# A change to a kernel

A Trainium2 kernel in raw Bass. Each change is traced through the code before it is run; then its result is given, and at the end why.

## The inputs

From the reference program:

~~~python
kernel_name = 'mk_gnn_preln_d4_gnn_r8_3b8757'
~~~

The reference program's inputs, by name, type and shape:

~~~text
x: float32 [12500, 32]
src: int32 [400000]
dst: int32 [400000]
edge_attr_3: float32 [400000, 3]
edge_attr_32: float32 [400000, 32]
edge_attr_5: float32 [400000, 5]
edge_weight1: float32 [400000, 1]
L1_gnn_Wq: float32 [32, 32]
L1_gnn_Wk: float32 [32, 32]
L1_gnn_Wv: float32 [32, 32]
L1_gnn_Wo: float32 [32, 32]
L2_gnn_W: float32 [32, 32]
L3_gnn_W: float32 [6, 8, 8]
~~~

## The kernel

This version passes the check below. Parts that the changes do not touch are left out, as marked.

~~~python
from contextlib import ExitStack
import math
import numpy as np
import concourse.bass as bass
from concourse import mybir
F32 = mybir.dt.float32
# ... lines 7 to 12 stand in the diff
P = 128
D = 32
G = 4
J = 25
CH = D * J
RING = 5
LAYERS = 4
PT = 14
# ... lines 21 to 29 stand in the diff
M_COL, Z_COL = D, D + D // 2
LAYER3_TERMS = [(0, 0), (0, 1)] + [(c, i) for c in (1, 2, 3) for i in (2, 3, 4)] + [(c, 5) for c in range(4, 9)]
def gnn_kernel(nc, x_in, src_c, src_pe, dst_c, dst_w, pattern_c, sh_c, wq, wk, wv, wo, w2, w3,
               c_ones, c_tri, c_group, c_iota, c_half, c_sel, c_expand, c_coupling, c_target, out):
    KT = x_in.shape[1]
    NCH = src_c.shape[0]
    TURNS = NCH // RING
    PIECES = KT // PT
    N_PAD = KT * P
    GE = NCH * CH
    E = G * GE
# ... lines 41 to 47 stand in the diff
    key_rows = nc.dram_tensor("key_rows", [NCH + 2, PE_MAX * P], I16, kind="Internal").ap()
    sums = nc.dram_tensor("sums", [E, D], F32, kind="Internal").ap()
    attn = nc.dram_tensor("attn", [E, 2 * D], F32, kind="Internal").ap()
    q_chunks = q_edges[0:E, :].rearrange("(c p j) f -> c p (j f)", p=P, j=J)
    sums_chunks = sums.rearrange("(c p j) f -> c p (j f)", p=P, j=J)
    attn_chunks = attn.rearrange("(c p j) f -> c p (j f)", p=P, j=J)
    with ExitStack() as ctx:
        def sb(name, shape, dt=F32):
            return ctx.enter_context(nc.sbuf_tensor(name, shape, dt))
        def sem(name):
            return ctx.enter_context(nc.semaphore(name))
# ... lines 59 to 65 stand in the diff
        part_mean = sb("part_mean", [P, 4, KT])
        part_bias = sb("part_bias", [P, 4, KT])
        counts = sb("counts", [P, KT])
        border = sb("border", [P, 3, 2 * D])
        ln = sb("ln", [P, 4, PT])
        aw = sb("aw", [P, 6, PT])
        idx = sb("idx", [P, RING, J], I32)
        first_idx = sb("first_idx", [G, 1], I32)
        first_q = sb("first_q", [G, D])
        rows = sb("rows", [P, RING, CH])
        edge_in = sb("edge_in", [P, RING, CH])
# ... lines 77 to 107 stand in the diff
        sel = sb("sel", [P, SH, P], BF16)
        staged = [0]
        def stage(parts, *shape):
            n = int(np.prod(shape))
            at, staged[0] = staged[0], staged[0] + n
            flat = node_rows[0:parts, at:at + n]
            return flat if len(shape) == 1 else flat.rearrange("p (a b) -> p a b", b=shape[1])
        sel_f = stage(P, SH * P)
# ... lines 116 to 124 left out
        t_sum = stage(P, SH, D)
        t_tmp = stage(P, D)
        early = work[:, 2:10, :].rearrange("p a c -> p (a c)")[:, 0:8 * KEYS].rearrange("p (a k) -> p a k", a=4)
        src_i, src_f = [early[:, k, :].bitcast(I32) for k in (0, 1)], [early[:, k, :] for k in (2, 3)]
        key_i16 = stage(P, -(-KEYS // 2)).bitcast(I16)[:, 0:KEYS]
        bd_q = sb("bd_q", [P, P])
        bd_vo = sb("bd_vo", [P, P])
        bd_w2 = sb("bd_w2", [P, P])
# ... lines 133 to 139 stand in the diff
        zeros_ready, q_zeroed = sem("zeros_ready"), sem("q_zeroed")
        idx_loaded, dwin_loaded, edge_loaded = sems("idx_loaded"), sems("dwin_loaded"), sems("edge_loaded")
        dst_loaded = sems("dst_loaded")
# ... lines 143 to 161 stand in the diff
        border_loaded = sem("border_loaded")
        prep_lhs, prep_ps = sem("prep_lhs"), sem("prep_ps")
        var_ready, std_ready = sem("var_ready"), sem("std_ready")
        part_in, part_exp = sem("part_in"), sem("part_exp")
        mix_in, mix_ps, mix_out = sem("mix_in"), sem("mix_ps"), sem("mix_out")
        x_ready, x_stored = sem("x_ready"), sem("x_stored")
        block = ctx.enter_context(nc.Block())
        def use(l, t):
            return t + (l * TURNS + 1)
        def gathers(l, t, after=1):
            each = 16 * (J - PE_COLS[l])
            return t * each + (after * each + (16 * TURNS * (J - PE_COLS[l - 2]) if l >= 2 else 0))
        tile_base = [sum((NCH + 1) * PE_COLS[k] for k in range(l)) for l in range(LAYERS)]
        one_hot_base = [tile_base[l] + sum(TILE_BUFS[0:l]) for l in range(LAYERS)]
        def tile_no(base, l, t, i):
            return base[l] + i if t is None else t * (RING * PE_COLS[l]) + (base[l] + i)
        def keys_use(l, t, chunk):
            n = l * (TURNS + (1 if chunk % RING < 2 else 0)) + chunk // RING + 1
            return n if t is None else t + n
        def chunk_no(l, t, r):
            return t * RING + (l * NCH + r + 1)
        mix_count = {0: 0, 1: PIECES, 2: 2 * PIECES}
        @block.sync
        def _(sp):
            sp.dma_start(xs[:, :, :], x_in).then_inc(x_loaded, 16)
            sp.dma_start(src_i[0], src_pe).then_inc(consts_loaded, 16)
            for tile, const in ((ones, c_ones), (tri, c_tri), (group_ones, c_group), (iota, c_iota), (half, c_half),
# ... lines 189 to 199 left out
            sp.dma_start(first_idx[:, :], dst_c[0, 0:P:D, 0:1], allow_slow_non_contiguous=True).then_inc(first_loaded, 16)
            def store_h(n):
# ... lines 202 to 208 stand in the diff
            sp.dma_start(key_rows.rearrange("c k -> (c k)").rearrange("(p n) -> p n", p=P), key_i16).then_inc(keys_stored, 16)
            def load_keys(l, t, chunk):
                n = PE_COLS[l] * P
                c = bass.ds(chunk if t is None else t * RING + chunk, 1)
                sp.dma_start(keys[:, chunk % RING, 0:n], key_rows[c, PE_MAX * P - n:PE_MAX * P].broadcast_to([P, n]))\
                    .then_inc(keys_loaded[chunk % RING], 16)
            for l in range(LAYERS):
                if l == 0:
                    sp.wait_ge(keys_stored, 16)
                else:
                    sp.wait_ge(one_hot_made, one_hot_base[l])
# ... lines 220 to 224 left out
                with sp.Fori(0, TURNS) as t:
                    for r in range(RING):
# ... lines 227 to 230 left out
                        for g in range(G):
                            sp.dma_start(dwin[D * g:D * g + D, r, :],
                                         dst_w[c, g, :].broadcast_to([D, CH + 1])).then_inc(dwin_loaded[r], 16)
                        if l == 0:
# ... lines 235 to 237 left out
                            sp.dma_start(dst_t[:, r, :], dst_c[c].rearrange("o p j -> (o p) j")).then_inc(dst_loaded[r], 16)
                        if l == 1:
                            sp.wait_ge(first_stored, 16)
                            sp.wait_ge(edge_used[r], t)
                            sp.dma_start(edge_in[:, r, :], q_chunks[c].rearrange("o p c -> (o p) c")).then_inc(edge_loaded[r], 16)
                        if l == 3:
                            sp.wait_ge(edge_used[r], t + TURNS)
                            sp.dma_start(edge_in[:, r, 0:J * SH], sh_c[c].rearrange("o p c -> (o p) c")).then_inc(edge_loaded[r], 16)
                        sp.wait_ge(one_hot_made, tile_no(one_hot_base, l, t, max(r - 2, 0) * PE_COLS[l]))
                        load_keys(l, t, r + 2)
                if l == 3:
                    sp.wait_ge(edge_used[0], 2 * TURNS)
                    sp.dma_start(edge_in[:, 0, 0:J * SH], sh_c[NCH]).then_inc(edge_loaded[0], 16)
# ... lines 251 to 258 left out
                for q in range(PIECES):
                    if l < LAYERS - 1:
                        store_h((l + 1) * PIECES + q)
                    if l == 0:
                        sp.wait_ge(q_ready, q + 1)
                        sp.dma_start(q_table[q * PT * P:(q + 1) * PT * P, :].rearrange("(k p) f -> p k f", p=P),
                                     node_rows[:, q * PC:(q + 1) * PC].rearrange("p (k f) -> p k f", f=D)).then_inc(q_stored, 16)
                    if l == LAYERS - 1:
                        sp.wait_ge(x_ready, q + 1)
                        sp.dma_start(out[:, q * PT:(q + 1) * PT, :], xs[:, q * PT:(q + 1) * PT, :]).then_inc(x_stored, 16)
            sp.wait_ge(x_stored, 16 * PIECES)
        @block.gpsimd
        def _(pool):
            for l in range(LAYERS):
                if l == 1:
                    pool.wait_ge(q_zeroed, 16 * TURNS)
                    for q in range(PIECES):
                        pool.wait_ge(q_ready, q + 1)
                        for k in range(q * PT, (q + 1) * PT):
                            nc.gpsimd.indirect_dma_start(
                                out=q_edges[:, :], out_offset=bass.IndirectOffsetOnAxis(ap=begin_row[:, k:k + 1], axis=0),
                                in_=node_rows[:, k * D:(k + 1) * D], in_offset=None).then_inc(q_scattered, 16)
# ... lines 281 to 283 left out
                        out=first_q[:, :], out_offset=None, in_=q_table[:, :],
                        in_offset=bass.IndirectOffsetOnAxis(ap=first_idx[:, :], axis=0)).then_inc(first_gathered, 16)
# ... lines 286 to 292 stand in the diff
                        pool.wait_ge(idx_loaded[r], use(l, t) * 16)
                        pool.sem_inc(chunk_begun, 1)
                        for j in range(J - PE_COLS[l]):
# ... lines 296 to 303 left out
                for k in range(KT):
                    nc.gpsimd.indirect_dma_start(
                        out=node_rows[:, k * width:(k + 1) * width], out_offset=None, in_=table[:, :],
                        in_offset=bass.IndirectOffsetOnAxis(ap=end_row[:, k:k + 1], axis=0)).then_inc(node_gathered[k // PT], 16)
        @block.scalar
        def _(act):
            def std(n):
                act.wait_ge(var_ready, n + 1)
                nc.scalar.activation(ln[:, 2, :], ln[:, 1, :], ACT.Sqrt, bias=eps[:, :], scale=1.0 / D).then_inc(std_ready, 1)
            def mix_copy(n, scale):
                act.wait_ge(mix_ps, n + 1)
                nc.scalar.activation(nT[:, 1, :], node_ps[:, 0:PC], ACT.Copy, scale=scale).then_inc(mix_out, 1)
            def store(l, t, r, chunks, width):
# ... lines 317 to 333 stand in the diff
                    act.wait_ge(keep_ready[r], use(1, t))
# ... lines 335 to 360 stand in the diff
        @block.tensor
        def _(pe):
            pe.wait_ge(prep_lhs, 1)
            nc.tensor.matmul(acc[:, 0, 0:D], w_t_wide[:, 0, :], w_t[:, 1, :], start=True, stop=True)
            nc.tensor.matmul(acc[:, 0, D:2 * D], w_t_wide[:, 1, :], w_in[:, 3, :], start=True, stop=True)
# ... lines 366 to 379 stand in the diff
                for i in range(PE_COLS[l]):
                    gather_tile(l, None, i)
            def gather_next(l, t, r, which):
                for q in which:
                    gather_tile(l, t, (r + 1) * PE_COLS[l] + q)
            pe.wait_ge(prep_lhs, 2)
            gather_first(0)
            with pe.Fori(0, TURNS) as t:
                for r in range(RING):
# ... lines 389 to 391 left out
                    for j in range(J):
                        last = nc.tensor.matmul(acc[:, 0, 0:KT], one_hot_lo[:, j, :], one_hot_hi[:, j, :],
                                                start=(j == 0), stop=(j == J - 1))
                    last.then_inc(counts_ready, 1)
# ... lines 396 to 402 stand in the diff
            for q in range(PIECES):
                mix(q, bd_q)
            gather_first(1)
            with pe.Fori(0, TURNS) as t:
                for r in range(RING):
# ... lines 408 to 410 left out
                    for a in range(2):
                        last = nc.tensor.matmul(acc[:, a, 0:HALF], group_ones[:, :], prod[:, a * HALF:(a + 1) * HALF],
                                                start=True, stop=True)
                    last.then_inc(score_ready, 1)
                    gather_next(1, t, r, range(1, PE_COLS[1]))
# ... lines 416 to 423 left out
            def spread(t, r, n):
                pe.wait_ge(weighted_ready[n % 3], t * (6 * RING) + (6 * r + n // 3))
                if n == 0:
                    pe.wait_ge(shT_ready, chunk_no(0, t, r))
# ... lines 428 to 430 left out
            def couple(t, r, n):
# ... lines 432 to 434 left out
                nc.tensor.matmul(acc[:, n % 2, 0:HALF], bd_t[:, n // 2, :], weighted[n % 3][:, 0:HALF],
                                 start=(n // 2 == 0), stop=(n // 2 == SH - 1)).then_inc(weighted_used[n % 3], 1)
# ... lines 437 to 447 left out
        def _(v):
            steps = [0]
            def link(ins):
                steps[0] += 1
                ins.then_inc(step, 1)
                v.wait_ge(step, steps[0])
            def by_edge(ap):
                return ap.rearrange("p (i j) -> p j i", j=J)
            def pairs(ap):
                return ap.rearrange("p a (n b) -> p a n b", b=2)
# ... lines 458 to 460 left out
            link(nc.vector.memset(qT, 0.0))
            nc.vector.memset(carry[:, :], 0.0).then_inc(zeros_ready, 1)
            nc.vector.memset(eps[:, :], LN_EPS)
# ... lines 464 to 471 stand in the diff
                sq = nt[:, 1, :].rearrange("p (k f) -> p k f", f=D)
                link(nc.vector.reduce_sum(ln[:, 0, :], x, axis=AX_X))
                link(nc.vector.tensor_scalar(ln[:, 0, :], ln[:, 0, :], -1.0 / D, None, ALU.mult))
                link(nc.vector.tensor_tensor(xc, x, spread_over(ln[:, 0, :], D), ALU.add))
                link(nc.vector.tensor_tensor(sq, xc, xc, ALU.mult))
# ... lines 477 to 495 stand in the diff
            link(nc.vector.tensor_scalar(src_f[1], src_f[0], 1.0 / H0, 0.5 / H0 - 0.5, ALU.mult, ALU.add))
# ... lines 497 to 501 left out
            link(nc.vector.tensor_scalar(src_i[1], src_i[0], P - 1, None, ALU.bitwise_and))
# ... lines 503 to 516 stand in the diff
                n = PE_COLS[l]
                at = chunk * PE_MAX + PE_MAX - n
                of = h0_of[:, bass.ds(at if t is None else t * (RING * PE_MAX) + at, n)]
                nc.vector.tensor_tensor(h0_mask[:, 0:n, :], of.unsqueeze(2).broadcast_to([P, n, H0]),
                                        iota[:, 0:H0].unsqueeze(1).broadcast_to([P, n, H0]), ALU.is_equal).then_inc(mask_made, 1)
            def pick(l, t, i):
                chunk, q, b = i // PE_COLS[l], i % PE_COLS[l], i % TILE_BUFS[l]
                if q == 0:
                    mask_h0(l, t, chunk)
                    v.wait_ge(mask_made, (t * RING if t is not None else 0) + (l * (NCH + 1) + chunk + 1))
                v.wait_ge(tile_ready, tile_no(tile_base, l, t, i + 1))
                if t is not None or tile_base[l] + i > 0:
                    v.wait_ge(picked, tile_no(tile_base, l, t, i))
                nc.vector.tensor_tensor(tile_rows[:, :].rearrange("p (h f) -> p h f", f=D),
                                        tile_banks[b][:, 0:H0 * D].rearrange("p (h f) -> p h f", f=D),
                                        spread_over(h0_mask[:, q, :], D), ALU.mult).then_inc(tile_used, 1)
                make_one_hot(l, t, i + TILE_BUFS[l])
                v.wait_ge(tile_used, tile_no(tile_base, l, t, i + 1))
                j = J - PE_COLS[l] + q
                nc.vector.reduce_sum(rows[:, chunk % RING, j * D:(j + 1) * D], tile_rows[:, :].rearrange("p (h f) -> p f h", f=D),
                                     axis=AX_X).then_inc(picked, 1)
# ... lines 538 to 542 left out
            def pick_next(l, t, r, which):
                for q in which:
                    pick(l, t, (r + 1) * PE_COLS[l] + q)
            def wait_rows(l, t, r):
                v.wait_ge(rows_gathered[l % 2][r], gathers(l, t))
                v.wait_ge(picked, tile_no(tile_base, l, t, (r + 1) * PE_COLS[l]))
# ... lines 549 to 560 left out
            v.wait_ge(prep_ps, 1)
# ... lines 562 to 578 left out
            def start_chunk(l, t, r):
                v.wait_ge(dwin_loaded[r], use(l, t) * (16 * G))
                nc.vector.tensor_tensor(keep, dwin[:, r, 1:CH + 1], dwin[:, r, 0:CH], ALU.is_equal).then_inc(keep_ready[r], 1)
# ... lines 582 to 584 left out
            with v.Fori(0, TURNS) as t:
                for r in range(RING):
                    at = [0]
                    def then(ins, r=r, at=at, t=t):
                        at[0] += 1
                        ins.then_inc(step, 1)
                        v.wait_ge(step, t * (RING * per_chunk) + (steps0 + r * per_chunk + at[0]))
# ... lines 592 to 610 left out
                    nc.vector.transpose(outs[:, r, 0:CH], by_edge(O)).then_inc(outs_ready[r], 1)
                    v.wait_ge(counts_ready, chunk_no(0, t, r))
                    v.wait_ge(counts_added, t * RING + r)
                    nc.vector.tensor_tensor(counts[:, :], counts[:, :], acc[:, 0, 0:KT], ALU.add).then_inc(counts_added, 1)
                    assert at[0] == per_chunk
            steps[0] += NCH * per_chunk
            v.wait_ge(prep_ps, 2)
# ... lines 618 to 660 left out
            def piece(q, width=D, at=0):
                return node_rows[:, q * PT * width:(q + 1) * PT * width].rearrange("p (k f) -> p k f", f=width)[:, :, at:at + D]
            agg = nt[:, 0, :].rearrange("p (k f) -> p k f", f=D)
            part = nt[:, 1, :].rearrange("p (k f) -> p k f", f=D)
            def parts_sum(rows_of_piece, weights):
                link(nc.vector.tensor_tensor(agg, rows_of_piece, spread_over(weights[:, 0, :], D), ALU.mult))
                for g in range(3):
                    link(nc.vector.tensor_tensor(part, spread_over(weights[:, g + 1, :], D),
                                                 border[:, g:g + 1, 0:D].broadcast_to([P, PT, D]), ALU.mult))
                    link(nc.vector.tensor_tensor(agg, agg, part, ALU.add))
            def mixed(n, rows_in, rows_out):
# ... lines 672 to 677 stand in the diff
                v.wait_ge(node_gathered[q], 16 * PT * (l + 1))
                return xs[:, q * PT:(q + 1) * PT, :], slice(q * PT, (q + 1) * PT)
# ... lines 680 to 691 stand in the diff
            pick_first(1)
            steps1 = steps[0]
            per_chunk1 = 11
            with v.Fori(0, TURNS) as t:
                for r in range(RING):
                    at = [0]
                    def then(ins, r=r, at=at, t=t):
                        at[0] += 1
                        ins.then_inc(step, 1)
                        v.wait_ge(step, t * (RING * per_chunk1) + (steps1 + r * per_chunk1 + at[0]))
# ... lines 702 to 704 left out
                    nc.vector.transpose(by_edge(hT), rows[:, r, :]).then_inc(rows_used[r], 1)
                    v.wait_ge(edge_loaded[r], use(1, t) * 16)
                    nc.vector.transpose(by_edge(qT), edge_in[:, r, :]).then_inc(edge_used[r], 1)
                    v.wait_ge(edge_used[r], t + 1)
                    then(nc.vector.tensor_tensor_scan(qh, keep, qT, carry[:, 0:1], ALU.mult, ALU.add))
                    nc.vector.tensor_tensor(prod, qh, hT, ALU.mult).then_inc(prod_ready, 1)
                    then(nc.vector.tensor_copy(carry[:, 0:1], qh[:, CH - 1:CH]))
                    pick_next(1, t, r, range(1))
                    v.wait_ge(nb_ready, n)
# ... lines 714 to 723 stand in the diff
                    then(nc.vector.tensor_tensor_scan(Z, u, d, carry[:, 1:2], ALU.mult, ALU.add))
                    then(nc.vector.tensor_tensor_scan(O, u, ph, carry[:, 2:3], ALU.mult, ALU.add))
                    then(nc.vector.tensor_copy(carry[:, 1:2], Z[:, CH - 1:CH]))
                    then(nc.vector.tensor_copy(carry[:, 2:3], O[:, CH - 1:CH]))
# ... lines 728 to 734 stand in the diff
                    nc.vector.transpose(row[:, :, D:2 * D], by_edge(mz)).then_inc(outs_ready[r], 1)
                    assert at[0] == per_chunk1
            steps[0] += NCH * per_chunk1
            for q in range(PIECES):
                x, ks = node_start(1, q)
                at_m, at_z = piece(q, 2 * D, D)[:, :, 0], piece(q, 2 * D, D)[:, :, Z_COL - M_COL]
                w, top, z = aw[:, 0:4, :], aw[:, 4, :], aw[:, 5, :]
                link(nc.vector.tensor_tensor(w[:, 0, :], at_m, part_mask[:, 0, ks], ALU.mult))
                link(nc.vector.tensor_tensor(w[:, 0, :], w[:, 0, :], part_bias[:, 0, ks], ALU.add))
                link(nc.vector.tensor_copy(top, w[:, 0, :]))
                for g in range(3):
                    link(nc.vector.scalar_tensor_tensor(out=w[:, g + 1, :], in0=part_mask[:, g + 1, ks], scalar=border[:, g, M_COL:M_COL + 1],
                                                        in1=part_bias[:, g + 1, ks], op0=ALU.mult, op1=ALU.add))
                    link(nc.vector.tensor_tensor(top, top, w[:, g + 1, :], ALU.max))
                nc.vector.tensor_tensor(w, w, top.unsqueeze(1).broadcast_to([P, 4, PT]), ALU.subtract).then_inc(part_in, 1)
                v.wait_ge(part_exp, q + 1)
                link(nc.vector.tensor_tensor(w, w, part_mask[:, :, ks], ALU.mult))
# ... lines 752 to 756 left out
                link(nc.vector.reciprocal(top, z))
# ... lines 758 to 769 stand in the diff
                v.wait_ge(outs_stored[r], (use(l, t) - 1) * 16)
                nc.vector.transpose(outs[:, r, 0:CH], by_edge(O)).then_inc(outs_ready[r], 1)
# ... lines 772 to 776 left out
            with v.Fori(0, TURNS) as t:
                for r in range(RING):
                    at = [0]
                    def then(ins, r=r, at=at, t=t):
                        at[0] += 1
                        ins.then_inc(step, 1)
                        v.wait_ge(step, t * (RING * per_chunk2) + (steps2 + r * per_chunk2 + at[0]))
                    start_chunk(2, t, r)
                    pick_next(2, t, r, range(PE_COLS[2]))
                    wait_rows(2, t, r)
                    nc.vector.transpose(by_edge(hT), rows[:, r, :]).then_inc(rows_used[r], 1)
                    v.wait_ge(rows_used[r], use(2, t))
                    plain_chunk(2, t, r, hT, then)
                    assert at[0] == per_chunk2
            steps[0] += NCH * per_chunk2
            for q in range(PIECES):
                x, ks = node_start(2, q)
                parts_sum(piece(q), part_mask[:, :, ks])
# ... lines 795 to 817 stand in the diff
            steps3 = steps[0]
            per_chunk3 = 5
            with v.Fori(0, TURNS) as t:
                for r in range(RING):
                    at = [0]
                    def then(ins, r=r, at=at, t=t):
                        at[0] += 1
                        ins.then_inc(step, 1)
                        v.wait_ge(step, t * (RING * per_chunk3) + (steps3 + r * per_chunk3 + at[0]))
                    wait_rows(3, t, r)
                    nc.vector.transpose(by_edge(hT), rows[:, r, :]).then_inc(rows_used[r], 1)
                    start_chunk(3, t, r)
                    v.wait_ge(rows_used[r], use(3, t))
                    for n in range(2 * SH):
# ... lines 832 to 843 left out
            for q in range(PIECES):
                x, ks = node_start(3, q)
                parts_sum(piece(q), part_mask[:, :, ks])
                nc.vector.tensor_tensor(x, x, agg, ALU.add).then_inc(x_ready, 1)
# ... lines 848 to 918 left out
def laid_out(a):
    n, e = a["x"].shape[0], a["src"].shape[0]
    KT = -(-n // (P * PT)) * PT
    NCH = e // (G * CH)
# ... lines 923 to 926 left out
    before = np.concatenate([np.full(1, -1, dst.dtype), dst[:-1]]).reshape(G, NCH, CH)[:, :, :1]
# ... lines 928 to 942 left out
def kernel(**inputs):
# ... lines 944 to 948 left out
    args = [nc.dram_tensor(name, a.shape, mybir.dt.from_np(a.dtype), kind="ExternalInput").ap() for name, a in arrays.items()]
    args.append(nc.dram_tensor("out", arrays["x_in"].shape, F32, kind="ExternalOutput").ap())
# ... lines 951 to 954 left out
~~~

## The check

Each version is built for the chip and then run in the instruction-level simulator with its race detector on. The run must end, and the outputs must be finite and agree with the reference within bounds. A version can fail by a data race, a semaphore race, a deadlock, NaN or inf, wrong values, a read of memory that it has not written, or a refusal by the build. The simulator fills memory that was never written with NaN and refuses most reads of bytes that still belong to an earlier tile.

## Change 1, to the kernel above

~~~diff
--- before.py
+++ after.py
@@ -7,6 +7,7 @@
 I32 = mybir.dt.int32
 I16 = mybir.dt.int16
 BF16 = mybir.dt.bfloat16
+F32R = mybir.dt.float32r
 ALU = mybir.AluOpType
 ACT = mybir.ActivationFunctionType
 AX_X = mybir.AxisListType.X
@@ -21,9 +22,9 @@
 SH = 9
 BIG = 1.0e30
 H0 = 14
-PE_COLS = (4, 3, 5, 2)
+PE_COLS = (6, 4, 6, 3)
 PE_MAX = max(PE_COLS)
-TILE_BUFS = (2, 3, 5, 2)
+TILE_BUFS = (3, 2, 3, 3)
 LN_EPS = 1.0e-5
 Z_EPS = 1.0e-6
 HALF = CH // 2
@@ -41,7 +42,7 @@
     PC = PT * D
     H1 = KT // H0
     KEYS = PE_MAX * (NCH + 2)
-    assert NCH % RING == 0 and KT % PT == 0
+    assert NCH % RING == 0 and KT % PT == 0 and all(RING * PE_COLS[l] % TILE_BUFS[l] == 0 for l in range(LAYERS))
     h_table = nc.dram_tensor("h_table", [N_PAD, D], F32, kind="Internal").ap()
     q_table = nc.dram_tensor("q_table", [N_PAD, D], F32, kind="Internal").ap()
     q_edges = nc.dram_tensor("q_edges", [E + N_PAD, D], F32, kind="Internal").ap()
@@ -59,7 +60,6 @@
         def sems(name, n=RING):
             return [sem(f"{name}{r}") for r in range(n)]
         xs = sb("xs", [P, KT, D])
-        hs = sb("hs", [P, KT, D])
         end_row = sb("end_row", [P, KT], I32)
         begin_row = sb("begin_row", [P, KT], I32)
         part_mask = sb("part_mask", [P, 4, KT])
@@ -77,31 +77,33 @@
         dwin = sb("dwin", [P, RING, CH + 1], I32)
         outs = sb("outs", [P, RING, 2 * CH])
         node_rows = outs[:, :, :].rearrange("p r c -> p (r c)")
-        h_parts = sb("h_parts", [P, 3, KT * D], BF16)
+        h_parts = sb("h_parts", [P, 2, KT * D], F32R)
         keys = sb("keys", [P, RING, PE_MAX * P], I16)
         h0_of = sb("h0_of", [P, KEYS], I16)
         h0_mask = sb("h0_mask", [P, PE_MAX, H0])
         tile_rows = sb("tile_rows", [P, H0 * D])
         target = sb("target", [P, H1, 2], I16)
-        one_hots = [sb(f"one_hot{b}", [P, H1, P], BF16)[:, :, :] for b in range(3)]
-        dst_t = sb("dst_t", [P, RING, J], I32)
+        one_hots = [sb(f"one_hot{b}", [P, H1, P], F32R) for b in range(3)]
+        bit_hots = [sb(f"bit_hot{b}", [P, H1, P], BF16)[:, :, :] for b in range(2)]
         work = sb("work", [P, 14, CH])
         (hT, qT, keep, qh, prod, u, d, Z, ph, O, mz_m, mz, nb, s_sb) = (work[:, k, :] for k in range(14))
         one_hot_lo = work[:, 5:7, :].rearrange("p a c -> p (a c)").bitcast(BF16).rearrange("p (j n) -> p j n", n=P)
         one_hot_hi = work[:, 7:9, :].rearrange("p a c -> p (a c)").bitcast(BF16)[:, 0:J * KT]\
             .rearrange("p (j n) -> p j n", n=KT)
-        nT, nt = work[:, 10:12, 0:PC], work[:, 12:14, 0:PC]
+        node_work = work[:, 10:14, :].rearrange("p a c -> p (a c)")[:, 0:6 * PC].rearrange("p (a c) -> p a c", c=PC)
+        h_new, nT, nt = node_work[:, 0:2, :], node_work[:, 2:4, :], node_work[:, 4:6, :]
         mx = sb("mx", [P, CH + 1])
         carry = sb("carry", [P, 4])
-        one_hots += [work[:, k, 0:H1 * P // 2].bitcast(BF16).rearrange("p (h n) -> p h n", n=P) for k in (5, 6)]
-        dst_parts = sb("dst_parts", [P, 2, J], I32)
-        dst_pairs = sb("dst_pairs", [P, 2, J, 2], I16)
-        sh_rest = sb("sh_rest", [P, J, SH])
-        sh_parts = sb("sh_parts", [P, CH], BF16)
-        shT = sb("shT", [P, CH], BF16)
+        sh_parts, shT = u[:, 0:CH // 2].bitcast(BF16), u[:, CH // 2:CH].bitcast(BF16)
+        sh_rest = d[:, 0:J * SH].rearrange("p (j c) -> p j c", c=SH)
+        rise = qT
         weighted = [qT, qh, prod]
-        ones = sb("ones", [P, P])
-        tri = sb("tri", [P, P])
+        bit_hots.append(nb[:, 0:H1 * P // 2].bitcast(BF16).rearrange("p (h n) -> p h n", n=P))
+        spare = work[:, 13, 6 * PC - 3 * CH:CH]
+        dst_t = spare[:, 0:RING * J].bitcast(I32).rearrange("p (r j) -> p r j", j=J)
+        dst_parts = spare[:, RING * J:RING * J + 2 * J].bitcast(I32).rearrange("p (a j) -> p a j", j=J)
+        dst_pairs = spare[:, RING * J + 2 * J:RING * J + 4 * J].bitcast(I16).rearrange("p (a j b) -> p a j b", j=J, b=2)
+        ones, tri = mx[:, 0:P], mx[:, P:2 * P]
         group_ones = sb("group_ones", [P, P])
         iota = sb("iota", [P, P], I16)
         half = sb("half", [P, 3])
@@ -133,7 +135,7 @@
         bd_t = sb("bd_t", [P, SH, P])
         banks = [ctx.enter_context(nc.psum_tensor(f"bank{b}", [P, 512], F32)) for b in range(6)]
         bcast = banks[0:3]
-        tile_banks = banks[3:5] + banks[0:3]
+        tile_banks = banks[3:6] + banks[0:2]
         node_ps = banks[5]
         acc = ctx.enter_context(nc.psum_tensor("acc", [P, 2, 512], F32))
         consts_loaded, weights_loaded, x_loaded = sem("consts_loaded"), sem("weights_loaded"), sem("x_loaded")
@@ -143,19 +145,19 @@
         rows_gathered = [sems(f"rows_gathered{a}_") for a in range(2)]
         chunk_begun = sem("chunk_begun")
         parts_ready, keys_ready, keys_stored, keys_loaded = sem("parts_ready"), sem("keys_ready"), sem("keys_stored"), sems("keys_loaded")
-        one_hot_made, tile_ready, tile_used, picked = sem("one_hot_made"), sem("tile_ready"), sem("tile_used"), sem("picked")
+        one_hot_made, one_hot_cast, tile_ready, tile_used, picked = sem("one_hot_made"), sem("one_hot_cast"), sem("tile_ready"), sem("tile_used"), sem("picked")
         rows_used, edge_used, keep_ready = sems("rows_used"), sems("edge_used"), sems("keep_ready")
         outs_ready, outs_stored = sems("outs_ready"), sems("outs_stored")
         one_hot_ready, counts_ready, counts_added = sem("one_hot_ready"), sem("counts_ready"), sem("counts_added")
         prod_ready, score_ready, score_copied, nb_ready = sem("prod_ready"), sem("score_ready"), sem("score_copied"), sem("nb_ready")
         decay_in, decay_ready, p_in, p_ready = sem("decay_in"), sem("decay_ready"), sem("p_in"), sem("p_ready")
-        mx_ready, mz_m_ready = sem("mx_ready"), sem("mz_m_ready")
+        mx_ready, rise_ready, mz_m_ready = sem("mx_ready"), sem("rise_ready"), sem("mz_m_ready")
         shT_ready = sem("shT_ready")
         bcast_ready, weighted_ready, weighted_used = sems("bcast_ready", 3), sems("weighted_ready", 3), sems("weighted_used", 3)
         msg_copied = sem("msg_copied")
         mask_made = sem("mask_made")
         step = sem("step")
-        h_ready, h_stored = sem("h_ready"), sem("h_stored")
+        h_ready, h_stored = sem("h_ready"), sems("h_stored", 2)
         q_ready, q_stored, q_scattered = sem("q_ready"), sem("q_stored"), sem("q_scattered")
         first_loaded, first_gathered, first_stored = sem("first_loaded"), sem("first_gathered"), sem("first_stored")
         node_index_ready, node_gathered = sem("node_index_ready"), sems("node_gathered", PIECES)
@@ -202,7 +204,7 @@
                 q = n % PIECES
                 sp.wait_ge(h_ready, n + 1)
                 sp.dma_start(h_table[q * PT * P:(q + 1) * PT * P, :].rearrange("(k p) f -> p k f", p=P),
-                             hs[:, q * PT:(q + 1) * PT, :]).then_inc(h_stored, 16)
+                             h_new[:, n % 2, :].rearrange("p (k f) -> p k f", f=D)).then_inc(h_stored[n % 2], 16)
             for q in range(PIECES):
                 store_h(q)
             sp.wait_ge(keys_ready, 1)
@@ -286,7 +288,8 @@
                     pool.wait_ge(first_gathered, 16)
                     pool.wait_ge(q_scattered, 16 * KT)
                     pool.dma_start(q_chunks[0, 0:P:D, 0:D], first_q[:, :]).then_inc(first_stored, 16)
-                pool.wait_ge(h_stored, 16 * PIECES * (l + 1))
+                for a in range(2):
+                    pool.wait_ge(h_stored[a], 16 * ((PIECES * (l + 1) + 1 - a) // 2))
                 with pool.Fori(0, TURNS) as t:
                     for r in range(RING):
                         pool.wait_ge(rows_used[r], use(l, t) - 1)
@@ -317,17 +320,29 @@
                 act.wait_ge(outs_ready[r], use(l, t))
                 act.dma_start(chunks[bass.ds(t * RING + r, 1)].rearrange("o p c -> (o p) c"),
                               outs[:, r, 0:width]).then_inc(outs_stored[r], 16)
+            def cast_one_hot(l, t, i):
+                act.wait_ge(one_hot_made, tile_no(one_hot_base, l, t, i + 1))
+                nc.scalar.activation(one_hots[i % TILE_BUFS[l]][:, :, :], bit_hots[i % TILE_BUFS[l]], ACT.Copy).then_inc(one_hot_cast, 1)
+            def cast_first(l):
+                for i in range(PE_COLS[l] + TILE_BUFS[l]):
+                    cast_one_hot(l, None, i)
+            def cast_next(l, t, r, which):
+                for q in which:
+                    cast_one_hot(l, t, (r + 1) * PE_COLS[l] + q + TILE_BUFS[l])
             for q in range(PIECES):
                 std(q)
             act.wait_ge(zeros_ready, 1)
+            cast_first(0)
             with act.Fori(0, TURNS) as t:
                 act.dma_start(q_edges[bass.ds(t * (RING * P * J), RING * P * J), :].rearrange("(p r a) f -> p r (a f)", p=P, r=RING),
                               qT.unsqueeze(1).broadcast_to([P, RING, CH])).then_inc(q_zeroed, 16)
                 for r in range(RING):
+                    cast_next(0, t, r, range(PE_COLS[0]))
                     store(0, t, r, sums_chunks, CH)
             for q in range(PIECES):
                 std(PIECES + q)
                 mix_copy(q, float(D) ** -0.5)
+            cast_first(1)
             with act.Fori(0, TURNS) as t:
                 for r in range(RING):
                     n = chunk_no(0, t, r)
@@ -335,26 +350,34 @@
                     nc.scalar.activation(nb, keep, ACT.Copy, scale=BIG, bias=-BIG).then_inc(nb_ready, 1)
                     act.wait_ge(score_ready, n)
                     nc.scalar.activation(s_sb.rearrange("p (a c) -> p a c", a=2), acc[:, :, 0:HALF], ACT.Copy).then_inc(score_copied, 1)
+                    cast_next(1, t, r, range(1))
+                    act.wait_ge(rise_ready, n)
+                    nc.scalar.activation(d, rise, ACT.Relu, scale=-1.0).then_inc(p_in, 1)
+                    nc.scalar.activation(u, rise, ACT.Relu).then_inc(decay_in, 1)
+                    act.wait_ge(p_in, n)
+                    nc.scalar.activation(d, d, ACT.Exp, scale=-1.0).then_inc(p_ready, 1)
                     act.wait_ge(decay_in, n)
-                    nc.scalar.activation(u, u, ACT.Exp).then_inc(decay_ready, 1)
-                    act.wait_ge(p_in, n)
-                    nc.scalar.activation(d, d, ACT.Exp).then_inc(p_ready, 1)
-                    act.wait_ge(mx_ready, n)
+                    nc.scalar.activation(u, u, ACT.Exp, scale=-1.0).then_inc(decay_ready, 1)
                     nc.scalar.activation(mz_m, mx[:, 1:CH + 1], ACT.Copy, scale=half[:, 0:1]).then_inc(mz_m_ready, 1)
+                    cast_next(1, t, r, range(1, PE_COLS[1]))
                     store(1, t, r, attn_chunks, 2 * CH)
             for q in range(PIECES):
                 act.wait_ge(part_in, q + 1)
                 nc.scalar.activation(aw[:, 0:4, :], aw[:, 0:4, :], ACT.Exp).then_inc(part_exp, 1)
                 mix_copy(PIECES + q, 1.0)
                 std(2 * PIECES + q)
+            cast_first(2)
             with act.Fori(0, TURNS) as t:
                 for r in range(RING):
+                    cast_next(2, t, r, range(PE_COLS[2]))
                     store(2, t, r, sums_chunks, CH)
             for q in range(PIECES):
                 mix_copy(2 * PIECES + q, 1.0)
                 std(3 * PIECES + q)
+            cast_first(3)
             with act.Fori(0, TURNS) as t:
                 for r in range(RING):
+                    cast_next(3, t, r, range(PE_COLS[3]))
                     act.wait_ge(weighted_used[2], t * (6 * RING) + (6 * r + 6))
                     nc.scalar.activation(s_sb.rearrange("p (a c) -> p a c", a=2), acc[:, :, 0:HALF], ACT.Copy).then_inc(msg_copied, 1)
                     store(3, t, r, sums_chunks, CH)
@@ -366,14 +389,14 @@
             nc.tensor.matmul(acc[:, 1, 0:6 * D], expand[:, :], w3_wide[:, :, :], start=True, stop=True).then_inc(prep_ps, 1)
             def gather_tile(l, t, i):
                 b = i % TILE_BUFS[l]
-                pe.wait_ge(one_hot_made, tile_no(one_hot_base, l, t, i + 1))
+                pe.wait_ge(one_hot_cast, tile_no(one_hot_base, l, t, i + 1))
                 if t is not None or i >= TILE_BUFS[l]:
                     pe.wait_ge(tile_used, tile_no(tile_base, l, t, i + 1 - TILE_BUFS[l]))
                 for h1 in range(H1):
-                    for part in range(3):
+                    for part in range(2):
                         last = nc.tensor.matmul(tile_banks[b][:, 0:H0 * D], one_hots[b][:, h1, :],
                                                 h_parts[:, part, h1 * H0 * D:(h1 + 1) * H0 * D],
-                                                start=(h1 == 0 and part == 0), stop=(h1 == H1 - 1 and part == 2))
+                                                start=(h1 == 0 and part == 0), stop=(h1 == H1 - 1 and part == 1))
                 last.then_inc(tile_ready, 1)
             def gather_first(l):
                 pe.wait_ge(parts_ready, PIECES * (l + 1))
@@ -396,7 +419,7 @@
                     gather_next(0, t, r, range(2, PE_COLS[0]))
             pe.wait_ge(counts_added, NCH)
             nc.tensor.matmul(acc[:, 0, 0:KT], tri[:, :], counts[:, :], start=True, stop=True)
-            nc.tensor.matmul(acc[:, 1, 0:KT], ones[:, :], counts[:, :], start=True, stop=True).then_inc(prep_ps, 1)
+            nc.tensor.matmul(acc[:, 1, 0:KT], ones, counts[:, :], start=True, stop=True).then_inc(prep_ps, 1)
             def mix(n, weight):
                 pe.wait_ge(mix_in, n + 1)
                 nc.tensor.matmul(node_ps[:, 0:PC], weight[:, :], nT[:, 0, :], start=True, stop=True).then_inc(mix_ps, 1)
@@ -464,8 +487,7 @@
             nc.vector.memset(bd_q[:, :], 0.0)
             nc.vector.memset(bd_vo[:, :], 0.0)
             nc.vector.memset(bd_t[:, :, :], 0.0)
-            nc.vector.memset(counts[:, :], 0.0)
-            link(nc.vector.memset(sh_parts[:, :], 0.0))
+            link(nc.vector.memset(counts[:, :], 0.0))
             def layer_norm(n, q):
                 x = xs[:, q * PT:(q + 1) * PT, :]
                 xc = nt[:, 0, :].rearrange("p (k f) -> p k f", f=D)
@@ -477,19 +499,19 @@
                 nc.vector.reduce_sum(ln[:, 1, :], sq, axis=AX_X).then_inc(var_ready, 1)
                 v.wait_ge(std_ready, n + 1)
                 link(nc.vector.reciprocal(ln[:, 3, :], ln[:, 2, :]))
-                nc.vector.scalar_tensor_tensor(out=hs[:, q * PT:(q + 1) * PT, :], in0=xc, scalar=0.0,
+                if n >= 2:
+                    v.wait_ge(h_stored[n % 2], 16 * (n // 2))
+                h = h_new[:, n % 2, :]
+                nc.vector.scalar_tensor_tensor(out=h.rearrange("p (k f) -> p k f", f=D), in0=xc, scalar=0.0,
                                                in1=spread_over(ln[:, 3, :], D), op0=ALU.max, op1=ALU.mult).then_inc(h_ready, 1)
-            def split_h(q):
-                h = hs[:, q * PT:(q + 1) * PT, :].rearrange("p k f -> p (k f)")
-                part = [h_parts[:, k, q * PC:(q + 1) * PC] for k in range(3)]
-                link(nc.vector.tensor_copy(part[0], h))
-                link(nc.vector.tensor_tensor(nt[:, 0, :], h, part[0], ALU.subtract))
-                link(nc.vector.tensor_copy(part[1], nt[:, 0, :]))
-                nc.vector.tensor_tensor(part[2], nt[:, 0, :], part[1], ALU.subtract).then_inc(parts_ready, 1)
+                v.wait_ge(h_ready, n + 1)
+                high, low = (h_parts[:, k, q * PC:(q + 1) * PC] for k in range(2))
+                link(nc.vector.tensor_copy(high, h))
+                nc.vector.tensor_tensor(low, h, high, ALU.subtract).then_inc(parts_ready, 1)
+                v.wait_ge(parts_ready, n + 1)
             v.wait_ge(x_loaded, 16)
             for q in range(PIECES):
                 layer_norm(q, q)
-                v.wait_ge(h_ready, q + 1)
             v.wait_ge(consts_loaded, 10 * 16)
             link(nc.vector.tensor_scalar(src_i[1], src_i[0], P.bit_length() - 1, None, ALU.logical_shift_right))
             link(nc.vector.tensor_copy(src_f[0], src_i[1]))
@@ -503,14 +525,13 @@
             link(nc.vector.tensor_copy(src_f[0][:, 0:KEYS], src_i[1][:, 0:KEYS]))
             nc.vector.scalar_tensor_tensor(out=key_i16, in0=src_f[1][:, 0:KEYS], scalar=float(P), in1=src_f[0][:, 0:KEYS],
                                            op0=ALU.mult, op1=ALU.add).then_inc(keys_ready, 1)
-            for q in range(PIECES):
-                split_h(q)
-                v.wait_ge(parts_ready, q + 1)
             def make_one_hot(l, t, i):
                 chunk, q = i // PE_COLS[l], i % PE_COLS[l]
                 v.wait_ge(keys_loaded[chunk % RING], keys_use(l, t, chunk) * 16)
                 by_pair = [P, H1, P // 2, 2]
-                nc.vector.tensor_tensor(pairs(one_hots[i % TILE_BUFS[l]]),
+                if t is not None or one_hot_base[l] + i >= 4:
+                    v.wait_ge(one_hot_cast, tile_no(one_hot_base, l, t, i + 1 - TILE_BUFS[l]))
+                nc.vector.tensor_tensor(pairs(bit_hots[i % TILE_BUFS[l]]),
                                         pairs(keys[:, chunk % RING, q * P:(q + 1) * P].unsqueeze(1)).broadcast_to(by_pair),
                                         target[:, :, :].unsqueeze(2).broadcast_to(by_pair), ALU.is_equal).then_inc(one_hot_made, 1)
             def mask_h0(l, t, chunk):
@@ -672,6 +693,10 @@
                 nc.vector.transpose(nT[:, 0, :], rows_in).then_inc(mix_in, 1)
                 v.wait_ge(mix_out, n + 1)
                 return nc.vector.transpose(rows_out, nT[:, 1, :])
+            def add_h(summand, q):
+                high, low = (h_parts[:, k, q * PC:(q + 1) * PC] for k in range(2))
+                link(nc.vector.tensor_tensor(nT[:, 0, :], high, low, ALU.add))
+                link(nc.vector.tensor_tensor(agg, summand, nT[:, 0, :].rearrange("p (k f) -> p k f", f=D), ALU.add))
             def node_start(l, q):
                 if q == 0:
                     v.wait_ge(border_loaded, 16 * (l + 1))
@@ -680,12 +705,10 @@
             for q in range(PIECES):
                 x, ks = node_start(0, q)
                 parts_sum(piece(q), part_mean[:, :, ks])
-                link(nc.vector.tensor_tensor(agg, agg, hs[:, ks, :], ALU.add))
+                add_h(agg, q)
                 link(nc.vector.tensor_tensor(x, x, agg, ALU.add))
                 layer_norm(PIECES + q, q)
-                v.wait_ge(h_ready, PIECES + q + 1)
-                split_h(q)
-                mixed(q, hs[:, ks, :].rearrange("p k f -> p (k f)"), node_rows[:, q * PC:(q + 1) * PC]).then_inc(q_ready, 1)
+                mixed(q, h_new[:, (PIECES + q) % 2, :], node_rows[:, q * PC:(q + 1) * PC]).then_inc(q_ready, 1)
                 v.wait_ge(q_ready, q + 1)
             nc.vector.memset(mx[:, 0:1], -BIG)
             link(nc.vector.memset(carry[:, :], 0.0))
@@ -714,10 +737,9 @@
                     v.wait_ge(score_copied, n)
                     nc.vector.tensor_tensor_scan(mx[:, 1:CH + 1], nb, s_sb, mx[:, 0:1], ALU.add, ALU.max).then_inc(mx_ready, 1)
                     v.wait_ge(mx_ready, n)
-                    then(nc.vector.tensor_tensor(u, mx[:, 0:CH], nb, ALU.add))
-                    nc.vector.tensor_tensor(u, u, mx[:, 1:CH + 1], ALU.subtract).then_inc(decay_in, 1)
-                    nc.vector.tensor_tensor(d, s_sb, mx[:, 1:CH + 1], ALU.subtract).then_inc(p_in, 1)
-                    pick_next(1, t, r, range(1, 2))
+                    then(nc.vector.tensor_tensor(rise, mx[:, 0:CH], nb, ALU.add))
+                    nc.vector.tensor_tensor(rise, s_sb, rise, ALU.subtract).then_inc(rise_ready, 1)
+                    pick_next(1, t, r, range(1, 3))
                     v.wait_ge(decay_ready, n)
                     v.wait_ge(p_ready, n)
                     then(nc.vector.tensor_tensor(ph, d, hT, ALU.mult))
@@ -728,7 +750,7 @@
                     v.wait_ge(mz_m_ready, n)
                     then(nc.vector.tensor_copy(mx[:, 0:1], mx[:, CH:CH + 1]))
                     then(nc.vector.scalar_tensor_tensor(out=mz, in0=Z, scalar=half[:, 1:2], in1=mz_m, op0=ALU.mult, op1=ALU.add))
-                    pick_next(1, t, r, range(2, PE_COLS[1]))
+                    pick_next(1, t, r, range(3, PE_COLS[1]))
                     v.wait_ge(outs_stored[r], (use(1, t) - 1) * 16)
                     row = outs[:, r, :].rearrange("p (j f) -> p j f", j=J)
                     then(nc.vector.transpose(row[:, :, 0:D], by_edge(O)))
@@ -758,12 +780,9 @@
                 link(nc.vector.tensor_tensor(w, w, top.unsqueeze(1).broadcast_to([P, 4, PT]), ALU.mult))
                 parts_sum(piece(q, 2 * D), w)
                 link(mixed(PIECES + q, nt[:, 0, :], nt[:, 1, :]))
-                link(nc.vector.tensor_tensor(agg, part, hs[:, ks, :], ALU.add))
+                add_h(part, q)
                 link(nc.vector.tensor_tensor(x, x, agg, ALU.add))
                 layer_norm(2 * PIECES + q, q)
-                v.wait_ge(h_ready, 2 * PIECES + q + 1)
-                split_h(q)
-                v.wait_ge(parts_ready, 2 * PIECES + q + 1)
             def plain_chunk(l, t, r, messages, then):
                 then(nc.vector.tensor_tensor_scan(O, keep, messages, carry[:, 3:4], ALU.mult, ALU.add))
                 then(nc.vector.tensor_copy(carry[:, 3:4], O[:, CH - 1:CH]))
@@ -795,23 +814,21 @@
                 link(mixed(2 * PIECES + q, nt[:, 0, :], nt[:, 1, :]))
                 link(nc.vector.tensor_tensor(x, x, part, ALU.add))
                 layer_norm(3 * PIECES + q, q)
-                v.wait_ge(h_ready, 3 * PIECES + q + 1)
-                split_h(q)
-                v.wait_ge(parts_ready, 3 * PIECES + q + 1)
             link(nc.vector.memset(carry[:, :], 0.0))
-            sh3 = sh_parts[:, :].rearrange("p (j c) -> p j c", c=D)
+            sh3 = sh_parts.rearrange("p (j c) -> p j c", c=D)
+            link(nc.vector.memset(sh_parts, 0.0))
             def split_sh(t, r, then):
                 r1 = (r + 1) % RING
                 v.wait_ge(edge_loaded[r1], 16 * (2 * TURNS + 1) if t is None else (t + (2 * TURNS + 1 + (r + 1) // RING)) * 16)
                 sh_f = edge_in[:, r1, 0:J * SH].rearrange("p (j c) -> p j c", c=SH)
                 then(nc.vector.tensor_copy(sh3[:, :, 0:SH], sh_f))
-                nc.vector.tensor_tensor(sh_rest[:, :, :], sh_f, sh3[:, :, 0:SH], ALU.subtract).then_inc(edge_used[r1], 1)
+                nc.vector.tensor_tensor(sh_rest, sh_f, sh3[:, :, 0:SH], ALU.subtract).then_inc(edge_used[r1], 1)
                 v.wait_ge(edge_used[r1], TURNS + 1 if t is None else t + (TURNS + 1 + (r + 1) // RING))
-                then(nc.vector.tensor_copy(sh3[:, :, SH:2 * SH], sh_rest[:, :, :]))
-                then(nc.vector.tensor_tensor(sh3[:, :, 2 * SH:3 * SH], sh_rest[:, :, :], sh3[:, :, SH:2 * SH], ALU.subtract))
+                then(nc.vector.tensor_copy(sh3[:, :, SH:2 * SH], sh_rest))
+                then(nc.vector.tensor_tensor(sh3[:, :, 2 * SH:3 * SH], sh_rest, sh3[:, :, SH:2 * SH], ALU.subtract))
                 if t is not None:
                     v.wait_ge(bcast_ready[2], t * (6 * RING) + 6 * (r + 1))
-                nc.vector.transpose(by_edge(shT[:, :]), sh_parts[:, :]).then_inc(shT_ready, 1)
+                nc.vector.transpose(by_edge(shT), sh_parts).then_inc(shT_ready, 1)
             split_sh(None, -1, link)
             pick_first(3)
             PICK_AFTER = [(2 * SH * (k + 1)) // (PE_COLS[3] + 1) for k in range(PE_COLS[3])]
~~~

### Trace

1. Hunks, in the diff's order:
 - F32R is added. PE_COLS becomes (6,4,6,3), TILE_BUFS (3,2,3,3), and a divisibility assert appears.
 - `hs` goes. `h_parts` becomes two F32R parts. `one_hots` become three F32R tiles, with BF16 `bit_hots` 0 and 1 and a third inside `nb`.
 - `h_new`, `nT`, `nt` share work 10..13. The dst tiles sit in the rest of work 13, the sh tiles in `u` and `d`, `rise` in `qT`, `ones`/`tri` in `mx`.
 - `tile_banks` becomes banks 3,4,5,0,1. `one_hot_cast` and `rise_ready` are new, and `h_stored` becomes two semaphores.
 - The scalar engine gains casts, and Relu ahead of the Exp for layer 1. PE waits on `one_hot_cast` and runs two parts. `split_h` folds into `layer_norm`, `add_h` replaces reads of `hs`, and the sh memset moves.

2. Shapes. PC = 448 and CH = 800. `node_work` takes 2688 of 3200 columns: `h_new` is 0..895 (work 10, work 11 up to 96), `nT` 896..1791 (work 11 from 96, work 12 up to 192), `nt` 1792..2687 (work 12 from 192, work 13 up to 288). `spare` is work 13 from 288, 512 wide; dst_t 125, dst_parts 50 and dst_pairs 50 fit. `early` is work 2..9, clear of `h_new`. Assert: 30%3, 20%2, 30%3 and 15%3 are all 0. In SBUF the removed tiles outweigh the growth for H1 up to 9.

3. Is a bit_hot overwritten before its cast? The guard is `one_hot_base[l] + i >= 4`, so layer 0 tile 3, which reuses slot 0, does not wait. But it is made inside pick(0,None,0) after `tile_ready` >= 1, and PE raised that after `one_hot_cast` >= 1. Every later tile i+3 follows tile_ready i+1 likewise. Closed.

4. Layer changes. Layer 1 tile 0 waits base1-1, and slot 0's last cast was base1-2. Layer 2 tile 0 waits base2-2, but slot 0's last cast was number base2-1, so that wait alone is short. Between them the vector engine waits on `mix_out` and `std_ready`, raised by later activations; the Trainium skill's PSUM page says the scalar queue is strict FIFO, so the casts are done. Closed by those waits.

5. `one_hots[b]` overwritten under a matmul? The cast of i+3 waits `one_hot_made`, and that tile was made after tile_ready i+1. Closed.

6. Bank 5 is both tile slot 2 and `node_ps`. The last picks from it precede `mix_in` on the vector engine, and PE waits `mix_in`. gather_first(2) reaches slot 2 only after casts whose one-hots were made after the last `mix_out`. Layer 3 keeps banks 0..2 for `bcast`. No collision.

7. Deadlock in layer 1, one trip. Tiles q=0,1 were cast in the trip before, as q=2,3 plus 2 buffers. `cast_next(range(1))` follows the score copy and needs only pick 0, which comes before the `nb_ready` wait. `pick_next(1, t, r, range(1, 3))` needs tile 2, cast there, before the `rise_ready` wait. Tile 3 is cast after `mz_m`, and pick 3 follows `mz_m_ready`. The cycle is open. In layers 0, 2 and 3 casts precede the store and need only picks, which do not need that store.

8. Softmax. rise = s - (mx_prev + nb). exp(-relu(-rise)) = exp(min(rise,0)), which is p, and exp(-relu(rise)) is the decay. At 2e30 the exponent gives 0, finite. `d` and `u` wait on `p_in` and `decay_in` before the in-place Exp. `mz_m` lost its `mx_ready` wait, but `rise_ready` comes after the vector engine's own wait on `mx_ready`. `qT` is rewritten only after `decay_ready`. Closed.

9. `h_new` reuse. n=2 waits h_stored[0] >= 16; n=3 waits h_stored[1] >= 16. The pool's counts, (PIECES*(l+1)+1-a)//2, match the stores of each parity. Does a late store still read work 10 when layer 1 writes `mz_m`? The pool waits both semaphores before the gathers, the vector engine waits `rows_gathered`, and `rise_ready` follows. Closed.

10. `add_h` reads h_parts piece q before `layer_norm` rewrites it, and all PE reads of the old parts precede the last picks. high plus low restores h; the one-hot is exact. F32R operands on both sides are made by engine writes of that dtype. `ones`/`tri` in `mx` are read before `prep_ps` 2, and mx[:,0:1] is set after it.

11. sh tiles: the memset follows layer 2, and `u` and `d` are free there. `sh_rest` 225 wide fits in `d`. `shT` is the upper 400 words of `u`, 800 BF16.

12. Leftover casts. Layer 0 ends with three one-hots no tile uses, the last in slot 2, i.e. `nb`. The scalar engine reads it, and the node phase writes `nt` and `nT` in work 12. No vector wait names that cast before parts_sum. What orders them? The cast stands before the last `store` on the scalar queue; that DMA raises `outs_stored`, and the node gathers of the stored table end in `node_gathered`, which the vector engine waits for. The lines joining `outs_stored` to the gathers are left out. The Trainium skill's PSUM page warns that the sequencer waits only for dispatch of earlier engine work, so issue of that DMA is not strictly completion of the cast. In time, a store wait, a DMA and a gather of microseconds each lie between. Layers 2 and 3 end the same way. This stays possible rather than shown.

13. Weighing: deadlock, banks, counts, values and aliasing close. The riskiest access is the last cast reading `nb` against the node phase's writes to `nt`, held by the scalar queue's order ahead of `store` and then by `v.wait_ge(node_gathered[q], 16 * PT * (l + 1))`. The forecast is a pass, with a data race there as the chief alternative.

Verdict before the run: it passes the check (chance of passing: 66 in 100).

### Result

The version failed with a data race.

~~~text
RaceCondition: Single-core race (core 0)
WRITE(work) without proper synchronization with prior op READ(work) which is Activation instruction #915, but this WRITE is only synchronized with Activation instructions through #912.
Prior Instruction I-4177 : ACT Activation wait:S[one_hot_made]>=R[Activation_tmp_4174] out=[dt.float32r@one_hot2_set:[[896, 128], [1, 896]]] in=[dt.bfloat16@work_set+19200:[[22400, 128], [1, 896]], 0, 1, 0] func=ActivationFunctionType.Copy  update:S[one_hot_cast]++1
Current Instruction I-8552 : DVE TensorTensor wait:S[node_gathered0]>=224 out=[dt.float32@work_set+9792:[[11200, 128], [1, 448]]] in=[dt.float32@outs_set:[[8000, 128], [1, 448]], dt.float32@part_mean_set:[[392, 128], [1, 14], [0, 32]]] op=AluOpType.mult  update:S[step]++1
~~~

## Trying a fix

Step 12 found this fault. Activation #915 is layer 0's last leftover cast, reading `nb` in float32 columns 9600 to 10047; `parts_sum` writes `nt` from 9792, synchronized only through #912. `node_start` must wait for all casts; placed there, it also covers layers 2 and 3.

~~~diff
--- before.py
+++ after.py
@@ -701,4 +701,5 @@
                 if q == 0:
                     v.wait_ge(border_loaded, 16 * (l + 1))
+                    v.wait_ge(one_hot_cast, one_hot_base[l] + (NCH + 1) * PE_COLS[l] + TILE_BUFS[l])
                 v.wait_ge(node_gathered[q], 16 * PT * (l + 1))
                 return xs[:, q * PT:(q + 1) * PT, :], slice(q * PT, (q + 1) * PT)
~~~

`cast_first` and NCH calls of `cast_next` give exactly (NCH + 1) * PE_COLS[l] + TILE_BUFS[l] casts per layer, so the wait covers the last read of `nb`. These casts need only one-hots made in picks before the node phase, so no cycle arises, and later casts are ordered after the wait. The remaining risk is a second fault in layers 1 to 3, or in the two-part float32r values, that this race hid. Chance of passing: 80 in 100.

The patched version passed the check.

The run confirms that waiting for every cast cures the fault; the patched version was not run on a chip. Layer 1 has two buffers and reads no one-hot from `nb`, so there the wait orders more than this fault needs, and no run tested the layers apart. "NCH calls of `cast_next`" is false for layer 1, which makes two per chunk; the total stands. "Need only one-hots" is also too short: the casts stand behind earlier waits on the scalar queue, such as `rise_ready` in layer 1, which work before the node phase meets too. That the first one-hots precede the node phase rests on left-out lines.

## Why change 1 failed

The rule that decides is the Trainium skill's PSUM page: the sequencer waits only for earlier work to be dispatched, while an increment on an engine instruction reports completion. Before the change the vector engine wrote the one-hots itself, in its own order, and no scalar read touched them. By the code a clobbered slot 2 spoils only `one_hot2`, which no matmul reads before layer 2 casts it anew.

The trace in hindsight. Step 12 found the exact pair, the overlap and the missing wait, and cited the dispatch rule. Step 13 then counted aliasing as closed and declared the access held by "the scalar queue's order ahead of `store`", contradicting it. The assumption was that microseconds of DMA could stand for an ordering; the printed semaphores carry none from that cast to `parts_sum`. Counting `cast_first` plus `cast_next` in layer 0, 9 + 6*NCH, against the (NCH + 1)*6 tiles that PE gathers shows three casts that no tile reports.

Step 12's "Layers 2 and 3 end the same way" is loose: in layer 3 the copy raising `msg_copied` follows the casts, though its waiter is not printed. Step 5 speaks only of i+3; layer 1 has two buffers.

Before the change slots 3 and 4, which only layer 2 used, lay in work 5 and 6, outside the node phase's scratch, and slots 0 to 2 had tiles of their own. The patched version keeps slot 2 in `nb` and has the vector engine wait for the casts.

To carry over. When a look-ahead buffer moves into shared scratch and another engine reads it, count the items produced beyond those consumed and find the semaphore that reports each last read before the scratch is rewritten. A DMA issued later on the reader's queue, with no wait that covers that read and no drain between, does not report it.
